# A change to a kernel

A Trainium2 kernel in Tile. Each change is traced through the code before it is run; then its result is given, and at the end why.

## The kernel

This version passes the check below.

~~~python
import math
from contextlib import ExitStack
import numpy as np
import concourse.bass as bass
import concourse.tile as tile
from concourse import mybir
from concourse._compat import with_exitstack
from concourse.masks import make_identity
F32 = mybir.dt.float32
I32 = mybir.dt.int32
AF = mybir.ActivationFunctionType
ALU = mybir.AluOpType
PSUM = bass.MemoryType.PSUM
DRAM = bass.MemoryType.DRAM
P = 128
MAGIC = 12582912.0
MAGIC12 = 3072.0
TWO_PI = 6.283185
INV_2PI = 1.0 / (2.0 * math.pi)
INV_2PI_HI = round(INV_2PI * 2**14) / 2**14
INV_2PI_LO = INV_2PI - INV_2PI_HI
LN2_HI = round(math.log(2.0) * 2**14) / 2**14
LN2_LO = math.log(2.0) - LN2_HI
LOG2E = 1.0 / math.log(2.0)
DRE, FHI, FLO, PHI, AMP, NAMPX, LR, LI = range(8)
NPAR = 8
Q = 128
SEGS = (1024, 1024)
TP = 4
ATAN = [
    c / (4 * math.pi)
    for c in (
        0.9999993329,
        -0.3332985605,
        0.1994653599,
        -0.1390853351,
        0.0964200441,
        -0.0559098861,
        0.0218612288,
        -0.0040540580,
    )
]
def _weave(*chains):
    chains = list(chains)
    while chains:
        for chain in list(chains):
            if chain in chains and next(chain, chain) is chain:
                chains = [c for c in chains if c is not chain]
            yield
def _exp(V, out, x, k, ki):
    V.tensor_scalar(x, x, -87.0, 88.0, ALU.max, ALU.min)
    yield
    V.tensor_scalar(k, x, LOG2E, MAGIC, ALU.mult, ALU.add)
    yield
    V.tensor_scalar(k, k, MAGIC, None, ALU.subtract)
    yield
    V.scalar_tensor_tensor(x, k, -LN2_HI, x, ALU.mult, ALU.add)
    yield
    V.scalar_tensor_tensor(x, k, -LN2_LO, x, ALU.mult, ALU.add)
    yield
    V.tensor_scalar(out, x, 1.0 / math.factorial(8), None, ALU.mult)
    yield
    V.tensor_scalar(ki, k, 127.0, float(2**23), ALU.add, ALU.mult)
    for d in range(7, 0, -1):
        V.scalar_tensor_tensor(out, out, 1.0 / math.factorial(d), x, ALU.add, ALU.mult)
        yield
    V.scalar_tensor_tensor(out, out, 1.0, ki.bitcast(F32), ALU.add, ALU.mult)
    yield
class _Parameters:
    def __init__(self, nc, pool, psp, ptab, wk, ident, log_dt, c_in, log_a_real, a_imag):
        self.nc, self.V, self.psp, self.ptab, self.wk, self.ident = nc, nc.vector, psp, ptab, wk, ident
        N = self.N = a_imag.shape[1]
        self.pool = pool
        self.logs = self.new("logs", N + 1)
        nc.scalar.dma_start(self.logs[:, 0:1], log_dt.rearrange("(h o) -> h o", o=1))
        nc.scalar.dma_start(self.logs[:, 1 : N + 1], log_a_real)
        self.aim = self.new("aim")
        nc.scalar.dma_start(self.aim, a_imag)
        self.cc = pool.tile([P, N, 2], F32, tag="cc", name="cc")
        nc.scalar.dma_start(self.cc, c_in)
        self.exps = self.new("exps", N + 1)
        self.dre, self.dim = self.new("dre"), self.new("dim")
        self.fhi, self.flo = self.new("fhi"), self.new("flo")
        self.turns = pool.tile([P, 2, 2, N], F32, tag="turns", name="turns")
        self.trig = pool.tile([P, 2, 2, N], F32, tag="trig", name="trig")
        self.half = self.new("half")
        self.em, self.mag, self.den = self.new("em"), self.new("mag"), self.new("den")
        self.ar, self.ai = self.new("ar"), self.new("ai")
        self.gr, self.gi = self.new("gr"), self.new("gi")
        self.phi = pool.tile([P, 2, N], F32, tag="phi", name="phi")
        self.turn1 = pool.tile([P, 2, N], F32, tag="turn1", name="turn1")
    def new(self, name, n=None, dtype=F32):
        return self.pool.tile([P, n or self.N], dtype, tag=name, name=name)
    def rates(self):
        N, V = self.N, self.V
        yield from _exp(V, self.exps, self.logs, self.new("xl_k", N + 1), self.new("xl_ki", N + 1, I32))
        dt = self.exps[:, 0:1]
        V.tensor_scalar(self.dim, self.aim, dt, None, ALU.mult)
        yield
        V.tensor_scalar(self.dre, self.exps[:, 1 : N + 1], dt, -1.0, ALU.mult, ALU.mult)
        yield
    def frequencies(self):
        V, dim, fhi, flo, turns = self.V, self.dim, self.fhi, self.flo, self.turns
        hi, lo = self.new("hi"), self.new("lo")
        tk = self.pool.tile([P, 2, self.N], F32, tag="tk", name="tk")
        V.tensor_scalar(lo, dim, 4097.0, None, ALU.mult)
        yield
        V.tensor_scalar(fhi, dim, INV_2PI, MAGIC12, ALU.mult, ALU.add)
        V.tensor_tensor(hi, lo, dim, ALU.subtract)
        yield
        V.tensor_scalar(fhi, fhi, MAGIC12, None, ALU.subtract)
        V.tensor_tensor(hi, lo, hi, ALU.subtract)
        yield
        V.tensor_scalar(turns[:, 0, 0, :], fhi, 1.0, None, ALU.mult)
        V.tensor_scalar(turns[:, 0, 1, :], fhi, float(Q), None, ALU.mult)
        V.tensor_tensor(lo, dim, hi, ALU.subtract)
        yield
        V.scalar_tensor_tensor(flo, hi, INV_2PI_HI, fhi, ALU.mult, ALU.subtract)
        V.tensor_scalar(tk, turns[:, 0], MAGIC, MAGIC, ALU.add, ALU.subtract)
        yield
        V.scalar_tensor_tensor(flo, lo, INV_2PI_HI, flo, ALU.mult, ALU.add)
        V.tensor_tensor(turns[:, 0], turns[:, 0], tk, ALU.subtract)
        yield
        V.scalar_tensor_tensor(flo, dim, INV_2PI_LO, flo, ALU.mult, ALU.add)
        yield
        for i, steps in enumerate((1.0, float(Q))):
            V.scalar_tensor_tensor(turns[:, 0, i, :], flo, steps, turns[:, 0, i, :], ALU.mult, ALU.add)
        yield
        V.tensor_scalar(tk, turns[:, 0], MAGIC, MAGIC, ALU.add, ALU.subtract)
        yield
        V.tensor_tensor(turns[:, 0], turns[:, 0], tk, ALU.subtract)
        yield
        V.tensor_scalar(turns[:, 1], turns[:, 0], 0.25, None, ALU.add)
        yield
        V.tensor_scalar(tk, turns[:, 1], MAGIC, MAGIC, ALU.add, ALU.subtract)
        yield
        V.tensor_tensor(turns[:, 1], turns[:, 1], tk, ALU.subtract)
        yield
    def sines(self):
        self.nc.scalar.activation(self.trig, self.turns, AF.Sin, scale=TWO_PI)
        self.nc.scalar.activation(self.half, self.turns[:, 0, 0, :], AF.Sin, scale=TWO_PI / 2)
    def decays(self):
        V, x, em = self.V, self.new("x"), self.em
        V.tensor_scalar(x, self.dre, -32.0, 1.0 / 64, ALU.max, ALU.mult)
        yield
        V.tensor_scalar(em, x, 1.0 / math.factorial(9), None, ALU.mult)
        yield
        for d in range(8, 0, -1):
            V.scalar_tensor_tensor(em, em, 1.0 / math.factorial(d), x, ALU.add, ALU.mult)
            yield
        for _ in range(6):
            V.scalar_tensor_tensor(em, em, 2.0, em, ALU.add, ALU.mult)
            yield
    def inverse(self):
        V, are, aim = self.V, self.exps[:, 1 : self.N + 1], self.aim
        big, tmp, ar, ai, den = self.new("big"), self.new("tmp0"), self.ar, self.ai, self.den
        V.scalar_tensor_tensor(big, aim, -1.0, aim, ALU.mult, ALU.max)
        yield
        V.tensor_tensor(big, big, are, ALU.max)
        yield
        V.reciprocal(big, big)
        yield
        V.scalar_tensor_tensor(ar, are, -1.0, big, ALU.mult, ALU.mult)
        V.tensor_tensor(ai, aim, big, ALU.mult)
        yield
        V.tensor_tensor(den, ar, ar, ALU.mult)
        V.tensor_tensor(tmp, ai, ai, ALU.mult)
        yield
        V.tensor_tensor(den, den, tmp, ALU.add)
        yield
        V.reciprocal(den, den)
        yield
        V.tensor_tensor(den, den, big, ALU.mult)
        yield
    def decay_of_chunk(self):
        arg = self.new("arg")
        self.V.tensor_scalar(arg, self.dre, float(Q), None, ALU.mult)
        yield
        yield from _exp(self.V, self.mag, arg, self.new("xm_k"), self.new("xm_ki", None, I32))
    def gains(self):
        V, trig, half, em = self.V, self.trig, self.half, self.em
        zr, zi, nr, ni = self.new("zr"), self.new("zi"), self.new("nr"), self.new("ni")
        t1, t2, gr, gi = self.new("t1"), self.new("t2"), self.gr, self.gi
        V.tensor_tensor(half, half, half, ALU.mult)
        V.tensor_tensor(zr, em, trig[:, 1, 0, :], ALU.mult)
        V.scalar_tensor_tensor(zi, em, 1.0, trig[:, 0, 0, :], ALU.add, ALU.mult)
        V.scalar_tensor_tensor(zr, half, -2.0, zr, ALU.mult, ALU.add)
        cr, ci = self.cc[:, :, 0], self.cc[:, :, 1]
        V.tensor_tensor(t1, ci, zi, ALU.mult)
        V.tensor_tensor(ni, cr, zi, ALU.mult)
        V.tensor_tensor(nr, cr, zr, ALU.mult)
        V.tensor_tensor(t2, ci, zr, ALU.mult)
        V.tensor_tensor(nr, nr, t1, ALU.subtract)
        V.tensor_tensor(ni, ni, t2, ALU.add)
        V.tensor_tensor(gr, nr, self.ar, ALU.mult)
        V.tensor_tensor(t2, nr, self.ai, ALU.mult)
        V.tensor_tensor(t1, ni, self.ai, ALU.mult)
        V.tensor_tensor(gi, ni, self.ar, ALU.mult)
        V.tensor_tensor(gr, gr, t1, ALU.add)
        V.tensor_tensor(gi, gi, t2, ALU.subtract)
        V.tensor_tensor(gr, gr, self.den, ALU.mult)
        V.tensor_tensor(gi, gi, self.den, ALU.mult)
        yield
    def phases(self):
        V, gr, gi, phi = self.V, self.gr, self.gi, self.phi[:, 0, :]
        a, b, z, zz = self.new("a"), self.new("b"), self.new("z"), self.new("zz")
        sw, neg = self.new("sw"), self.new("neg")
        V.scalar_tensor_tensor(a, gr, -1.0, gr, ALU.mult, ALU.max)
        V.scalar_tensor_tensor(b, gi, -1.0, gi, ALU.mult, ALU.max)
        yield
        V.tensor_tensor(z, a, b, ALU.max)
        V.tensor_tensor(sw, b, a, ALU.is_gt)
        yield
        V.tensor_scalar(z, z, 1e-30, None, ALU.max)
        V.tensor_tensor(a, a, b, ALU.min)
        yield
        V.reciprocal(z, z)
        yield
        V.tensor_tensor(z, z, a, ALU.mult)
        yield
        V.tensor_tensor(zz, z, z, ALU.mult)
        V.tensor_scalar(neg, gr, 0.0, None, ALU.is_lt)
        yield
        V.tensor_scalar(phi, zz, ATAN[7], None, ALU.mult)
        yield
        for d in range(6, 0, -1):
            V.scalar_tensor_tensor(phi, phi, ATAN[d], zz, ALU.add, ALU.mult)
            yield
        V.scalar_tensor_tensor(phi, phi, ATAN[0], z, ALU.add, ALU.mult)
        yield
        for mirror, at in ((sw, 0.125), (neg, 0.25)):
            V.tensor_scalar(a, phi, -2.0, at, ALU.mult, ALU.add)
            yield
            V.tensor_tensor(a, a, mirror, ALU.mult)
            yield
            V.tensor_tensor(phi, phi, a, ALU.add)
            yield
        V.tensor_scalar(a, gi, 0.0, -2.0, ALU.is_lt, ALU.mult)
        yield
        V.scalar_tensor_tensor(phi, a, 1.0, phi, ALU.add, ALU.mult)
        yield
        V.tensor_scalar(self.phi[:, 1, :], phi, 0.25, None, ALU.add)
        yield
    def phase_sines(self):
        self.nc.scalar.activation(self.turn1, self.phi, AF.Sin, scale=TWO_PI)
    def sizes(self):
        V, gr, gi = self.V, self.gr, self.gi
        sin, cos = self.turn1[:, 0, :], self.turn1[:, 1, :]
        self.wr, self.wi = self.new("wr"), self.new("wi")
        p, q, self.amp = self.new("p"), self.new("q"), self.new("amp")
        V.tensor_tensor(p, sin, sin, ALU.mult)
        V.tensor_tensor(q, sin, cos, ALU.mult)
        yield
        V.tensor_scalar(p, p, -4.0, 2.0, ALU.mult, ALU.add)
        V.scalar_tensor_tensor(q, q, 4.0, gi, ALU.mult, ALU.mult)
        yield
        V.tensor_tensor(p, p, gr, ALU.mult)
        yield
        V.tensor_tensor(self.amp, p, q, ALU.add)
        yield
        V.tensor_tensor(self.wr, self.amp, cos, ALU.mult)
        V.scalar_tensor_tensor(self.wi, self.amp, -1.0, sin, ALU.mult, ALU.mult)
        yield
    def steps_of_chunk(self):
        self.lr, self.li = self.new("lr"), self.new("li")
        self.V.tensor_tensor(self.lr, self.mag, self.trig[:, 1, 1, :], ALU.mult)
        self.V.tensor_tensor(self.li, self.mag, self.trig[:, 0, 1, :], ALU.mult)
        yield
    def spread(self, name, *rows):
        N, V = self.N, self.V
        out = self.pool.tile([P, 4, 2, N], F32, tag=name, name=name)
        for i, (src, scale) in enumerate(rows):
            V.tensor_scalar(out[:, i], src.unsqueeze(1).to_broadcast([P, 2, N]), scale, None, ALU.mult)
        return out
    def lay(self, name, rows, n, to, swapped=None):
        ps = self.psp.tile([P, 4, P], F32, tag="tr", name=name, bufs=2)
        for k in range(n):
            self.nc.tensor.transpose(ps[:, k, :], rows[:, k].rearrange("p a n -> p (a n)"), self.ident)
        for f in range(2):
            lanes = slice(f * self.N, (f + 1) * self.N)
            got = ps[lanes, 0:n, :].rearrange("p k (j f d) -> p f k j d", f=2, d=2)
            self.V.tensor_copy(to(lanes, f, n), got[:, f])
            if swapped is not None:
                self.V.tensor_copy(to(lanes, f, n)[:, swapped], got[:, 1 - f, swapped])
    def row(self, r0):
        return lambda lanes, f, n: self.ptab[lanes, r0 : r0 + n, :].rearrange("p k (j d) -> p k j d", d=2)
    def weight(self, lanes, f, n):
        return self.wk[lanes, 0:n, :, f].rearrange("p k (j d) -> p k j d", d=2)
@with_exitstack
def cond_resid_ssm_kernel(
    ctx: ExitStack,
    tc: tile.TileContext,
    x: bass.AP,
    cond: bass.AP,
    length: bass.AP,
    weights: bass.AP,
    log_dt: bass.AP,
    c_in: bass.AP,
    log_a_real: bass.AP,
    a_imag: bass.AP,
    d_in: bass.AP,
    out: bass.AP,
):
    nc = tc.nc
    ctx.enter_context(tc.manual_schedule())
    B, C, L = x.shape
    S = weights.shape[0]
    N = a_imag.shape[1]
    NS = len(SEGS)
    SL = SEGS[0]
    HL = SL // 2
    KK = HL // Q
    NQ = 2 * KK
    BK = 512
    NP = C // 2
    GP = 8 // KK
    NG = NP // GP
    CG = 2 * GP
    NT = NP // TP
    NE = Q + 1
    KP = 2 * Q
    assert sum(SEGS) == L and set(SEGS) == {SL} and KK == 4
    assert C == P == Q and B == P // 2 and N == P // 2 and TP * Q == BK
    const = ctx.enter_context(tc.tile_pool(name="const", bufs=1))
    tab = ctx.enter_context(tc.tile_pool(name="tab", bufs=1))
    big = ctx.enter_context(tc.tile_pool(name="big", bufs=10))
    s0 = ctx.enter_context(tc.tile_pool(name="s0", bufs=9))
    dram = ctx.enter_context(tc.tile_pool(name="dram", bufs=1, space=DRAM))
    psp = ctx.enter_context(tc.tile_pool(name="psp", bufs=1, space=PSUM))
    scr = [dram.tile([P, C, HL], F32, tag=f"scr{s}", name=f"scr{s}") for s in range(NS)]
    kpad = dram.tile([C, KP], F32, tag="kpad", name="kpad")
    btd = dram.tile([NG, P, GP * 4 * N], F32, tag="btd", name="btd")
    carry = dram.tile([NP, P, 2, B], F32, tag="carry", name="carry")
    rowid = const.tile([P, B], I32, tag="rowid", name="rowid")
    ident = const.tile([P, P], F32, tag="ident", name="ident")
    ptab = const.tile([P, NPAR, NP], F32, tag="ptab", name="ptab")
    wk = const.tile([P, 2, NP, 2], F32, tag="wk", name="wk")
    drow = const.tile([2, NP], F32, tag="drow", name="drow")
    quarter = const.tile([P, 1], F32, tag="quarter", name="quarter")
    steps = const.tile([P, NE], F32, tag="steps", name="steps")
    mask = const.tile([P, NS, HL], I32, tag="mask", name="mask")
    xbs, w1s = {}, {}
    BT = 2
    QB = SL // BK
    AHEAD = 9
    WAHEAD = 7
    w_rows = weights.rearrange("s c d -> (s c) d")
    def fetch(s, n):
        xbs[s, n] = big.tile([P, BT, SL], F32, tag="x", name=f"xb_{s}_{n}")
        src = x[n * BT : (n + 1) * BT, :, s * SL : (s + 1) * SL]
        nc.sync.dma_start(xbs[s, n], src.rearrange("b c t -> c b t"))
    def weigh(s, b):
        w1s[s, b] = s0.tile([P, C], F32, tag="w1", name=f"w1_{s}_{b}")
        nc.gpsimd.indirect_dma_start(
            out=w1s[s, b],
            out_offset=None,
            in_=w_rows,
            in_offset=bass.IndirectOffsetOnAxis(ap=rowid[:, b : b + 1], axis=0),
        )
    def add_one(s, b):
        nc.vector.tensor_tensor(w1s[s, b], w1s[s, b], ident, ALU.add)
    def project(s, b, q, ps, n_banks=1):
        n, r = divmod(b, BT)
        own = xbs[s, n][:, r, :]
        for k in range(n_banks):
            cols = slice((q + k) * BK, (q + k + 1) * BK)
            nc.tensor.matmul(ps[:, k], w1s[s, b], own[:, cols], start=True, stop=True)
        cols = slice(q * BK, (q + n_banks) * BK)
        nc.scalar.copy(own[:, cols], ps.rearrange("p k t -> p (k t)"))
        if q + n_banks == QB:
            to = scr[s].rearrange("(f b) c t -> b c f t", f=2)[b]
            nc.scalar.dma_start(to, own.rearrange("c (f t) -> c f t", f=2))
            del w1s[s, b]
            if r == BT - 1:
                del xbs[s, n]
    ADD = 4
    def batch0(b):
        if b % BT == 0 and b // BT + AHEAD < B // BT:
            fetch(0, b // BT + AHEAD)
        if b + WAHEAD < B:
            weigh(0, b + WAHEAD)
        if b + ADD < B:
            add_one(0, b + ADD)
        project(0, b, 0, psp.tile([P, QB, BK], F32, tag="y", name=f"p0_0_{b}", bufs=2), QB)
    V = nc.vector
    es = [tab.tile([P, TP, 2, NE], F32, tag=f"e{g}", name=f"e_{g}") for g in range(NT)]
    def par_of(row, g, i):
        return ptab[:, row, g * TP + i : g * TP + i + 1]
    def exps(g):
        for i in range(TP):
            nc.scalar.activation(es[g][:, i, 0, :], steps, AF.Exp, scale=par_of(DRE, g, i))
    with tc.tile_pool(name="setup", bufs=1) as setup:
        ci = setup.tile([P, B], I32, tag="ci", name="ci")
        nc.sync.dma_start(ci, cond.rearrange("(o b) -> o b", o=1).to_broadcast([P, B]))
        par = _Parameters(nc, setup, psp, ptab, wk, ident, log_dt, c_in, log_a_real, a_imag)
        chi = setup.tile([P, 1], I32, tag="chi", name="chi")
        chf = setup.tile([P, 1], F32, tag="chf", name="chf")
        nc.gpsimd.iota(chi, [[0, 1]], base=0, channel_multiplier=1)
        make_identity(nc, ident)
        for n in range(AHEAD):
            fetch(0, n)
        cf = setup.tile([P, B], F32, tag="cf", name="cf")
        ck = setup.tile([P, B], F32, tag="ck", name="ck")
        V.tensor_copy(chf, chi)
        V.memset(quarter, math.pi / 2)
        V.memset(wk, 0.0)
        zero = setup.tile([P, Q], F32, tag="zero", name="zero")
        V.memset(zero, 0.0)
        V.tensor_copy(cf, ci)
        V.tensor_scalar(ck, cf, 0.0, float(S), ALU.is_lt, ALU.mult)
        V.tensor_tensor(cf, cf, ck, ALU.add)
        V.tensor_scalar(cf, cf, 0.0, float(S - 1), ALU.max, ALU.min)
        V.tensor_scalar(cf, cf, float(C), chf, ALU.mult, ALU.add)
        V.tensor_copy(rowid, cf)
        for b in range(WAHEAD):
            weigh(0, b)
        li = setup.tile([P, 1], I32, tag="li", name="li")
        with nc.allow_non_contiguous_dma(reason="128 gains and 64 lengths"):
            nc.scalar.dma_start(
                drow.rearrange("c (j d) -> c j d", d=2), d_in.rearrange("(j c d) -> c j d", c=2, d=2)
            )
            for f in range(2):
                nc.scalar.dma_start(li[f * B : (f + 1) * B, :], length.rearrange("(b o) -> b o", o=1))
        nc.scalar.dma_start(kpad[:, Q:KP], zero)
        stepi = setup.tile([P, NE], I32, tag="stepi", name="stepi")
        ti = setup.tile([P, HL], I32, tag="ti", name="ti")
        nc.gpsimd.iota(stepi, [[-1, NE]], base=Q, channel_multiplier=0)
        nc.gpsimd.iota(ti, [[1, HL]], base=0, channel_multiplier=0)
        def run(chain, n=None):
            for _ in chain if n is None else zip(range(n), chain):
                pass
        lf = setup.tile([P, 1], F32, tag="lf", name="lf")
        tf = setup.tile([P, HL], F32, tag="tf", name="tf")
        def masks():
            V.tensor_scalar(drow, drow, 1.0, None, ALU.add)
            V.tensor_copy(lf, li)
            V.tensor_copy(steps, stepi)
            yield
            V.tensor_copy(tf, ti)
            yield
            V.tensor_scalar(tf[B:P], tf[B:P], float(HL), None, ALU.add)
            yield
            for s in range(NS):
                if s:
                    V.tensor_scalar(tf, tf, float(SL), None, ALU.add)
                    yield
                V.tensor_scalar(mask[:, s, :], tf, lf, None, ALU.is_lt)
                yield
        run(par.rates())
        freq = par.frequencies()
        others = _weave(par.decays(), par.decay_of_chunk(), par.inverse())
        for b in range(ADD):
            run(_weave(freq, others), 8)
            add_one(0, b)
        run(freq)
        rows = par.spread("rows1", (par.dre, 1.0), (par.fhi, 1.0), (par.flo, 1.0))
        run(others, 12)
        for b in range(3):
            batch0(b)
        par.sines()
        run(others)
        batch0(3)
        par.lay("ppar_1", rows, 3, par.row(DRE))
        run(par.gains())
        phases = _weave(par.phases(), masks(), par.steps_of_chunk())
        for b in range(4, 10):
            batch0(b)
            run(phases, 12)
            if b >= 6:
                exps(b - 6)
        run(phases)
        rows = par.spread("rows2", (par.phi[:, 0, :], 1.0))
        par.phase_sines()
        par.lay("ppar_2", rows, 1, par.row(PHI))
        run(par.sizes())
        batch0(10)
        rows = par.spread("rows3", (par.amp, 1.0), (par.amp, -1.0), (par.lr, 1.0), (par.li, 1.0))
        batch0(11)
        par.lay("ppar_3", rows, 4, par.row(AMP), swapped=1)
        rows = par.spread("rows4", (par.wr, 1.0), (par.wi, 1.0))
        par.lay("ppar_4", rows, 2, par.weight)
    ts, ks = {}, {}
    tmp = tc.tile_pool(name="tmp", bufs=1)
    tmps = tmp.__enter__()
    def angles(g):
        t = ts[g] = tmps.tile([P, 2, TP, NE], F32, tag="t", name=f"t_{g}", bufs=4)
        a, r = t[:, 0], t[:, 1]
        for i in range(TP):
            V.tensor_scalar(a[:, i, :], steps, par_of(FHI, g, i), None, ALU.mult)
            yield
        V.tensor_scalar(r, a, MAGIC, MAGIC, ALU.add, ALU.subtract)
        yield
        V.tensor_tensor(a, a, r, ALU.subtract)
        yield
        for i in range(TP):
            V.tensor_scalar(r[:, i, :], steps, par_of(FLO, g, i), par_of(PHI, g, i), ALU.mult, ALU.add)
            yield
        V.tensor_tensor(a, a, r, ALU.add)
        yield
        V.tensor_scalar(r, a, MAGIC, MAGIC, ALU.add, ALU.subtract)
        yield
        V.tensor_tensor(a, a, r, ALU.subtract)
        yield
        V.scalar_tensor_tensor(r, a, -1.0, a, ALU.mult, ALU.max)
        later(2, sines, g)
        if g % 4 == 3 and g + 1 < NT:
            for k in range(4):
                later(2 + (k + 1) // 2, exps, g + 1 + k)
        yield
    def sines(g):
        nc.scalar.activation(ts[g][:, 0], ts[g][:, 0], AF.Sin, scale=TWO_PI)
        nc.scalar.activation(ts[g][:, 1], ts[g][:, 1], AF.Sin, bias=quarter, scale=-TWO_PI)
    def products(g):
        V.tensor_tensor(es[g][:, :, 1, :], ts[g][:, 0], es[g][:, :, 0, :], ALU.mult)
        yield
        V.tensor_tensor(es[g][:, :, 0, :], ts[g][:, 1], es[g][:, :, 0, :], ALU.mult)
        del ts[g]
        for lag, step in ((1, lags), (2, keep_lags), (4, gain_lags), (6, store_lags)):
            later(lag, step, g)
        yield
    def lags(g):
        pk = ks[g] = psp.tile([2, TP, Q], F32, tag="tr", name=f"pk_{g}", bufs=2)
        for i in range(TP):
            for part in range(2):
                w = wk[:, part, g * TP + i, :]
                nc.tensor.matmul(pk[:, i, :], w, es[g][:, i, part, 1:NE], start=(part == 0), stop=(part == 1))
    def keep_lags(g):
        krow = tmps.tile([2, TP, Q], F32, tag="krow", name=f"krow_{g}", bufs=3)
        nc.scalar.copy(krow, ks[g])
        ks[g] = krow
    def gain_lags(g):
        last = ks[g][:, :, Q - 1]
        V.tensor_tensor(last, last, drow[:, g * TP : (g + 1) * TP], ALU.add)
    def store_lags(g):
        h0 = 2 * g * TP
        nc.gpsimd.dma_start(kpad[h0 : h0 + 2 * TP, 0:Q].rearrange("(p c) q -> c p q", c=2), ks.pop(g))
    SPAN = 28
    pieces = [(s, b, q) for s in range(1, NS) for b in range(B) for q in range(QB)]
    FILL = 12
    begun = told = added = done = 0
    def due(i):
        return min(len(pieces), FILL + (len(pieces) - FILL) * (i + 1) // SPAN)
    def some(n):
        nonlocal done
        for s, b, q in pieces[done : done + n]:
            project(s, b, q, psp.tile([P, 1, BK], F32, tag="tr", name=f"p0_{s}_{b}_{q}", bufs=2))
            done += 1
    def fetches(n):
        nonlocal begun
        while begun < min(n + BT * QB, len(pieces)):
            fetch(pieces[begun][0], pieces[begun][1] // BT)
            begun += BT * QB
    def weights_for(n):
        nonlocal told
        while told < min(n, len(pieces)):
            weigh(*pieces[told][:2])
            told += QB
    def add_ones(n):
        nonlocal added
        while added < min(n, len(pieces)):
            add_one(*pieces[added][:2])
            added += QB
    plan = {}
    def later(lag, step, g):
        plan.setdefault(now + lag, []).append((step, g))
    def tables():
        for g in range(NT + 2):
            if g < NT:
                yield from angles(g)
            elif g > NT:
                yield from [None] * 12
            if g >= 2:
                yield from products(g - 2)
    making = tables()
    for now in range(12, B + 7):
        if now < B:
            batch0(now)
        for step, g in plan.pop(now, ()):
            step(g)
        for _ in range(6):
            next(making, None)
        if now == 60:
            fetches(FILL)
            weights_for(FILL)
    assert not plan and next(making, None) is None
    tmp.__exit__(None, None, None)
    s1 = ctx.enter_context(tc.tile_pool(name="s1", bufs=2))
    xs, us, ss, bts, tts, ys = {}, {}, {}, {}, {}, {}
    half = [slice(0, B), slice(B, P)]
    NI = NS * NG
    def seg(i):
        return divmod(i, NG)
    def load(i):
        s, g = seg(i)
        xs[i] = big.tile([P, CG, HL], F32, tag="x", name=f"x_{i}")
        nc.sync.dma_start(xs[i], scr[s][:, g * CG : (g + 1) * CG, :])
    def toeplitz(i):
        s, g = seg(i)
        tts[i] = s1.tile([P, CG, Q], F32, tag="tt", name=f"tt_{i}")
        row = kpad[g * CG : (g + 1) * CG, :]
        nc.gpsimd.dma_start(tts[i], bass.AP(row.tensor, row.offset, [[1, P], [KP, CG], [1, Q]]))
    def input_weights(i):
        s, g = seg(i)
        bts[i] = s1.tile([P, GP, 4, N], F32, tag="bt", name=f"bt_{i}")
        if s > 0:
            nc.sync.dma_start(bts[i].rearrange("p d k m -> p (d k m)"), btd[g])
            return
        pb = psp.tile([P, GP, 4, N], F32, tag="tr", name=f"pb_{i}", bufs=2)
        for d in range(GP):
            pair = g * GP + d
            for part in range(2):
                to = pb[:, d, part : 4 - part : 3 - 2 * part, :]
                nc.tensor.transpose(to, es[pair // TP][:, pair % TP, part, 1:NE], ident)
        nc.scalar.copy(bts[i], pb)
    def keep_weights(i):
        s, g = seg(i)
        if s == 0 and NS > 1:
            nc.sync.dma_start(btd[g], bts[i].rearrange("p d k m -> p (d k m)"))
    def channel(n):
        return n % 2 * 2 + n // 2
    def turn(i, n):
        c = channel(n)
        u = s1.tile([P, KK, P], F32, tag="u", name=f"u_{i}_{n}", bufs=CG + 2)
        tr = psp.tile([P, KK, P], F32, tag="tr", name=f"tr_{i}_{n}", bufs=2)
        for k in range(KK):
            nc.tensor.transpose(tr[:, k, :], xs[i][:, c, k * Q : (k + 1) * Q], ident)
        nc.scalar.copy(u, tr)
        us[i, n] = u
    def states(i):
        s, g = seg(i)
        ss[i] = s1.tile([P, GP, 3, KK + 1, 2, B], F32, tag="s", name=f"s_{i}", bufs=2)
        first = ss[i][:, :, :, 0, 0, :]
        if s == 0:
            nc.gpsimd.memset(first, 0.0)
        else:
            for d in range(GP):
                nc.gpsimd.dma_start(first[:, d, 0:2], carry[g * GP + d])
    def inputs(i, n):
        s, g = seg(i)
        d, c = divmod(n, 2)
        nv = BK - B if s == NS - 1 else BK
        v = psp.tile([P, BK], F32, tag="v", name=f"v_{i}_{n}", bufs=2)
        w = bts[i][:, d, 2 * c : 2 * c + 2, :].rearrange("p k m -> p (k m)")
        nc.tensor.matmul(v[:, 0:nv], w, us[i, n].rearrange("p k r -> p (k r)")[:, 0:nv], start=True, stop=True)
        for part, row in ((0, AMP), (1, NAMPX)):
            lanes = half[c ^ part]
            own = ss[i][half[c], d, part, 1:, :, :].rearrange("p k f b -> p (k f b)")
            amp = ptab[lanes, row, g * GP + d : g * GP + d + 1]
            nc.scalar.activation(own[:, 0:nv], v[lanes, 0:nv], AF.Copy, scale=amp)
    def scan(i, lo, hi):
        s, g = seg(i)
        st = ss[i]
        def times(row, new, src, own, d):
            pair = g * GP + d
            factor = ptab[:, row, pair : pair + 1]
            nc.vector.scalar_tensor_tensor(new[:, d, 0:2], src, factor, own[:, d, 0:2], ALU.mult, ALU.add)
        for m in range(max(lo, 1 if s == 0 else 0), min(hi, NQ if s < NS - 1 else NQ - 1)):
            f, k = divmod(m, KK)
            old, own = st[:, :, :, k, f, :], st[:, :, :, k + 1, f, :]
            new = st[:, :, :, 0, 1, :] if m == KK - 1 else own
            for d in range(GP):
                times(LR, new, old[:, d, 0:2], own, d)
                if d == 0:
                    nc.vector.tensor_scalar(old[:, :, 2], old[:, :, 0], -1.0, None, ALU.mult)
            for d in range(GP):
                times(LI, new, old[:, d, 1:3], new, d)
    def carry_on(i):
        s, g = seg(i)
        if s < NS - 1:
            for d in range(GP):
                nc.gpsimd.dma_start(carry[g * GP + d], ss[i][:, d, 0:2, KK, 1, :])
    def inside(i, n):
        if n % 2 == 0:
            ys[i, n // 2] = psp.tile([P, 2, KK, Q], F32, tag="y", name=f"y_{i}_{n}", bufs=2)
        y = ys[i, n // 2][:, n % 2]
        u = us.pop((i, n))
        for k in range(KK):
            nc.tensor.matmul(
                y[:, k, :], u[:, k, :], tts[i][:, n, :], start=(k == 0), stop=False, skip_group_check=True
            )
    def outputs(i, d):
        s, g = seg(i)
        pair = g * GP + d
        st = ss[i]
        e = es[pair // TP]
        for k in range(KK):
            for part in range(2):
                for c in range(2):
                    nc.tensor.matmul(
                        ys[i, d][:, c, k, :],
                        st[half[c], d, part, k, :, :].rearrange("p f b -> p (f b)"),
                        e[half[c], pair % TP, part, 0:Q],
                        start=False,
                        stop=(part == 1),
                        skip_group_check=True,
                    )
        keep_k = mask[:, s, :].rearrange("r (k t) -> r k t", k=KK)
        nc.vector.copy_predicated(
            xs[i][:, d::2, :].rearrange("r c (k t) -> r c k t", k=KK),
            keep_k.unsqueeze(1).to_broadcast([P, 2, KK, Q]),
            ys.pop((i, d))[:, :, :, ::-1],
        )
    def store(i):
        s, g = seg(i)
        for f in range(2):
            t0 = s * SL + f * HL
            nc.sync.dma_start(out[:, g * CG : (g + 1) * CG, t0 : t0 + HL], xs[i][half[f]])
        del xs[i]
    def iteration(i):
        nxt = i + 1 < NI
        if i + 2 < NI and seg(i + 2)[0] > 0:
            input_weights(i + 2)
        if i + 3 < NI:
            load(i + 3)
        fetches(due(i + 1))
        weights_for(due(i + 2))
        if nxt:
            toeplitz(i + 1)
            if seg(i + 1)[0] == 0:
                input_weights(i + 1)
            states(i + 1)
        quota = due(i) - done
        for n in range(CG):
            if nxt:
                turn(i + 1, n)
            if nxt and n > 0:
                inputs(i + 1, n - 1)
            if i >= 0:
                inside(i, n)
            some(quota * (n + 1) // CG - quota * n // CG)
        if i > 0:
            store(i - 1)
        if i >= 0:
            carry_on(i)
        if nxt:
            inputs(i + 1, CG - 1)
            keep_weights(i + 1)
            add_ones(due(i + 1))
            scan(i + 1, 0, 2 if seg(i + 1)[0] == 0 else 1)
        for d in range(GP):
            if i >= 0:
                outputs(i, d)
            if nxt and d == 0:
                scan(i + 1, 2, 3) if seg(i + 1)[0] == 0 else scan(i + 1, 1, 2)
        if nxt:
            scan(i + 1, 3 if seg(i + 1)[0] == 0 else 2, NQ)
    add_ones(FILL)
    load(0)
    load(1)
    some(8)
    for i in range(-1, NI):
        iteration(i)
    store(NI - 1)
_INS = [
    "x",
    "itok_B_0_15",
    "itok_B_78_3631",
    "L0_cond_weights",
    "L1_cond_log_dt",
    "L1_cond_C",
    "L1_cond_log_A_real",
    "L1_cond_A_imag",
    "L1_cond_D",
]
def kernel(**inputs):
    import concourse.bacc as bacc
    from concourse.bass_utils import run_bass_kernel_spmd
    nc = bacc.Bacc("TRN2", target_bir_lowering=False, num_devices=1)
    arrays, args = {}, []
    for name in _INS:
        a = np.ascontiguousarray(inputs[name])
        arrays[f"in_{name}_dram"] = a
        args.append(nc.dram_tensor(f"in_{name}_dram", a.shape, mybir.dt.from_np(a.dtype), kind="ExternalInput").ap())
    shape = arrays["in_x_dram"].shape
    args.append(nc.dram_tensor("out_0_dram", shape, F32, kind="ExternalOutput").ap())
    with tile.TileContext(nc) as tc:
        cond_resid_ssm_kernel(tc, *args)
    r = run_bass_kernel_spmd(nc, [arrays], core_ids=[0])
    return r.results[0]["out_0_dram"]
~~~

## The check

Each version is built for the chip and then run in the instruction-level simulator with its race detector on. The run must end, and the outputs must be finite and agree with the reference within bounds. A version can fail by a data race, a semaphore race, a deadlock, NaN or inf, wrong values, a read of memory that it has not written, or a refusal by the build. The simulator fills memory that was never written with NaN and refuses most reads of bytes that still belong to an earlier tile. Tile gives a tile its slot at its first write; tiles of one tag take their slots in the order in which the code first writes them, while other ready work may be reordered; a deadlock over slots is found when the kernel is built.

## Change 1, to the kernel above

~~~diff
--- before.py
+++ after.py
@@ -22,8 +22,9 @@
 LN2_HI = round(math.log(2.0) * 2**14) / 2**14
 LN2_LO = math.log(2.0) - LN2_HI
 LOG2E = 1.0 / math.log(2.0)
-DRE, FHI, FLO, PHI, AMP, NAMPX, LR, LI = range(8)
-NPAR = 8
+DRE, FHI, FLO, PHI = range(4)
+AMP, NAMPX, LR, LI = range(4)
+NPAR = 4
 Q = 128
 SEGS = (1024, 1024)
 TP = 4
@@ -67,8 +68,8 @@
     V.scalar_tensor_tensor(out, out, 1.0, ki.bitcast(F32), ALU.add, ALU.mult)
     yield
 class _Parameters:
-    def __init__(self, nc, pool, psp, ptab, wk, ident, log_dt, c_in, log_a_real, a_imag):
-        self.nc, self.V, self.psp, self.ptab, self.wk, self.ident = nc, nc.vector, psp, ptab, wk, ident
+    def __init__(self, nc, pool, psp, wk, ident, log_dt, c_in, log_a_real, a_imag):
+        self.nc, self.V, self.psp, self.wk, self.ident = nc, nc.vector, psp, wk, ident
         N = self.N = a_imag.shape[1]
         self.pool = pool
         self.logs = self.new("logs", N + 1)
@@ -282,8 +283,8 @@
             self.V.tensor_copy(to(lanes, f, n), got[:, f])
             if swapped is not None:
                 self.V.tensor_copy(to(lanes, f, n)[:, swapped], got[:, 1 - f, swapped])
-    def row(self, r0):
-        return lambda lanes, f, n: self.ptab[lanes, r0 : r0 + n, :].rearrange("p k (j d) -> p k j d", d=2)
+    def row(self, table, r0):
+        return lambda lanes, f, n: table[lanes, r0 : r0 + n, :].rearrange("p k (j d) -> p k j d", d=2)
     def weight(self, lanes, f, n):
         return self.wk[lanes, 0:n, :, f].rearrange("p k (j d) -> p k j d", d=2)
 @with_exitstack
@@ -321,44 +322,35 @@
     KP = 2 * Q
     assert sum(SEGS) == L and set(SEGS) == {SL} and KK == 4
     assert C == P == Q and B == P // 2 and N == P // 2 and TP * Q == BK
+    I8 = mybir.dt.uint8
     const = ctx.enter_context(tc.tile_pool(name="const", bufs=1))
     tab = ctx.enter_context(tc.tile_pool(name="tab", bufs=1))
     big = ctx.enter_context(tc.tile_pool(name="big", bufs=10))
-    s0 = ctx.enter_context(tc.tile_pool(name="s0", bufs=9))
+    s0 = ctx.enter_context(tc.tile_pool(name="s0", bufs=4))
     dram = ctx.enter_context(tc.tile_pool(name="dram", bufs=1, space=DRAM))
     psp = ctx.enter_context(tc.tile_pool(name="psp", bufs=1, space=PSUM))
     scr = [dram.tile([P, C, HL], F32, tag=f"scr{s}", name=f"scr{s}") for s in range(NS)]
     kpad = dram.tile([C, KP], F32, tag="kpad", name="kpad")
     btd = dram.tile([NG, P, GP * 4 * N], F32, tag="btd", name="btd")
     carry = dram.tile([NP, P, 2, B], F32, tag="carry", name="carry")
-    rowid = const.tile([P, B], I32, tag="rowid", name="rowid")
+    ci = const.tile([1, B], I32, tag="ci", name="ci")
+    wres = const.tile([P, S, C], F32, tag="wres", name="wres")
     ident = const.tile([P, P], F32, tag="ident", name="ident")
     ptab = const.tile([P, NPAR, NP], F32, tag="ptab", name="ptab")
-    wk = const.tile([P, 2, NP, 2], F32, tag="wk", name="wk")
-    drow = const.tile([2, NP], F32, tag="drow", name="drow")
-    quarter = const.tile([P, 1], F32, tag="quarter", name="quarter")
-    steps = const.tile([P, NE], F32, tag="steps", name="steps")
-    mask = const.tile([P, NS, HL], I32, tag="mask", name="mask")
+    mask = const.tile([P, NS, HL], I8, tag="mask", name="mask")
     xbs, w1s = {}, {}
     BT = 2
     QB = SL // BK
     AHEAD = 9
-    WAHEAD = 7
-    w_rows = weights.rearrange("s c d -> (s c) d")
+    WAHEAD = 3
     def fetch(s, n):
         xbs[s, n] = big.tile([P, BT, SL], F32, tag="x", name=f"xb_{s}_{n}")
         src = x[n * BT : (n + 1) * BT, :, s * SL : (s + 1) * SL]
         nc.sync.dma_start(xbs[s, n], src.rearrange("b c t -> c b t"))
     def weigh(s, b):
         w1s[s, b] = s0.tile([P, C], F32, tag="w1", name=f"w1_{s}_{b}")
-        nc.gpsimd.indirect_dma_start(
-            out=w1s[s, b],
-            out_offset=None,
-            in_=w_rows,
-            in_offset=bass.IndirectOffsetOnAxis(ap=rowid[:, b : b + 1], axis=0),
-        )
-    def add_one(s, b):
-        nc.vector.tensor_tensor(w1s[s, b], w1s[s, b], ident, ALU.add)
+        at = nc.gpsimd.value_load(ci[:, b : b + 1], min_val=0, max_val=S - 1)
+        nc.gpsimd.tensor_copy(w1s[s, b], wres[:, bass.ds(at, 1), :].rearrange("p s d -> p (s d)"))
     def project(s, b, q, ps, n_banks=1):
         n, r = divmod(b, BT)
         own = xbs[s, n][:, r, :]
@@ -373,45 +365,46 @@
             del w1s[s, b]
             if r == BT - 1:
                 del xbs[s, n]
-    ADD = 4
     def batch0(b):
         if b % BT == 0 and b // BT + AHEAD < B // BT:
             fetch(0, b // BT + AHEAD)
         if b + WAHEAD < B:
             weigh(0, b + WAHEAD)
-        if b + ADD < B:
-            add_one(0, b + ADD)
         project(0, b, 0, psp.tile([P, QB, BK], F32, tag="y", name=f"p0_0_{b}", bufs=2), QB)
     V = nc.vector
     es = [tab.tile([P, TP, 2, NE], F32, tag=f"e{g}", name=f"e_{g}") for g in range(NT)]
     def par_of(row, g, i):
-        return ptab[:, row, g * TP + i : g * TP + i + 1]
+        return gtab[:, row, g * TP + i : g * TP + i + 1]
     def exps(g):
         for i in range(TP):
             nc.scalar.activation(es[g][:, i, 0, :], steps, AF.Exp, scale=par_of(DRE, g, i))
+    early = tc.tile_pool(name="early", bufs=1)
+    earlies = early.__enter__()
+    gtab = earlies.tile([P, NPAR, NP], F32, tag="gtab", name="gtab")
+    wk = earlies.tile([P, 2, NP, 2], F32, tag="wk", name="wk")
+    drow = earlies.tile([2, NP], F32, tag="drow", name="drow")
+    quarter = earlies.tile([P, 1], F32, tag="quarter", name="quarter")
+    steps = earlies.tile([P, NE], F32, tag="steps", name="steps")
     with tc.tile_pool(name="setup", bufs=1) as setup:
-        ci = setup.tile([P, B], I32, tag="ci", name="ci")
-        nc.sync.dma_start(ci, cond.rearrange("(o b) -> o b", o=1).to_broadcast([P, B]))
-        par = _Parameters(nc, setup, psp, ptab, wk, ident, log_dt, c_in, log_a_real, a_imag)
-        chi = setup.tile([P, 1], I32, tag="chi", name="chi")
-        chf = setup.tile([P, 1], F32, tag="chf", name="chf")
-        nc.gpsimd.iota(chi, [[0, 1]], base=0, channel_multiplier=1)
+        craw = setup.tile([1, B], I32, tag="craw", name="craw")
+        nc.scalar.dma_start(craw, cond.rearrange("(o b) -> o b", o=1))
+        nc.sync.dma_start(wres, weights.rearrange("s c d -> c s d"))
+        par = _Parameters(nc, setup, psp, wk, ident, log_dt, c_in, log_a_real, a_imag)
         make_identity(nc, ident)
         for n in range(AHEAD):
             fetch(0, n)
-        cf = setup.tile([P, B], F32, tag="cf", name="cf")
-        ck = setup.tile([P, B], F32, tag="ck", name="ck")
-        V.tensor_copy(chf, chi)
+        cf = setup.tile([1, B], F32, tag="cf", name="cf")
+        ck = setup.tile([1, B], F32, tag="ck", name="ck")
         V.memset(quarter, math.pi / 2)
         V.memset(wk, 0.0)
         zero = setup.tile([P, Q], F32, tag="zero", name="zero")
         V.memset(zero, 0.0)
-        V.tensor_copy(cf, ci)
+        V.tensor_copy(cf, craw)
         V.tensor_scalar(ck, cf, 0.0, float(S), ALU.is_lt, ALU.mult)
         V.tensor_tensor(cf, cf, ck, ALU.add)
         V.tensor_scalar(cf, cf, 0.0, float(S - 1), ALU.max, ALU.min)
-        V.tensor_scalar(cf, cf, float(C), chf, ALU.mult, ALU.add)
-        V.tensor_copy(rowid, cf)
+        V.tensor_copy(ci, cf)
+        V.tensor_tensor(wres, wres, ident.unsqueeze(1).to_broadcast([P, S, C]), ALU.add)
         for b in range(WAHEAD):
             weigh(0, b)
         li = setup.tile([P, 1], I32, tag="li", name="li")
@@ -449,9 +442,7 @@
         run(par.rates())
         freq = par.frequencies()
         others = _weave(par.decays(), par.decay_of_chunk(), par.inverse())
-        for b in range(ADD):
-            run(_weave(freq, others), 8)
-            add_one(0, b)
+        run(_weave(freq, others), 32)
         run(freq)
         rows = par.spread("rows1", (par.dre, 1.0), (par.fhi, 1.0), (par.flo, 1.0))
         run(others, 12)
@@ -460,7 +451,7 @@
         par.sines()
         run(others)
         batch0(3)
-        par.lay("ppar_1", rows, 3, par.row(DRE))
+        par.lay("ppar_1", rows, 3, par.row(gtab, DRE))
         run(par.gains())
         phases = _weave(par.phases(), masks(), par.steps_of_chunk())
         for b in range(4, 10):
@@ -471,12 +462,12 @@
         run(phases)
         rows = par.spread("rows2", (par.phi[:, 0, :], 1.0))
         par.phase_sines()
-        par.lay("ppar_2", rows, 1, par.row(PHI))
+        par.lay("ppar_2", rows, 1, par.row(gtab, PHI))
         run(par.sizes())
         batch0(10)
         rows = par.spread("rows3", (par.amp, 1.0), (par.amp, -1.0), (par.lr, 1.0), (par.li, 1.0))
         batch0(11)
-        par.lay("ppar_3", rows, 4, par.row(AMP), swapped=1)
+        par.lay("ppar_3", rows, 4, par.row(ptab, AMP), swapped=1)
         rows = par.spread("rows4", (par.wr, 1.0), (par.wi, 1.0))
         par.lay("ppar_4", rows, 2, par.weight)
     ts, ks = {}, {}
@@ -537,7 +528,7 @@
     SPAN = 28
     pieces = [(s, b, q) for s in range(1, NS) for b in range(B) for q in range(QB)]
     FILL = 12
-    begun = told = added = done = 0
+    begun = told = done = 0
     def due(i):
         return min(len(pieces), FILL + (len(pieces) - FILL) * (i + 1) // SPAN)
     def some(n):
@@ -555,11 +546,6 @@
         while told < min(n, len(pieces)):
             weigh(*pieces[told][:2])
             told += QB
-    def add_ones(n):
-        nonlocal added
-        while added < min(n, len(pieces)):
-            add_one(*pieces[added][:2])
-            added += QB
     plan = {}
     def later(lag, step, g):
         plan.setdefault(now + lag, []).append((step, g))
@@ -584,6 +570,7 @@
             weights_for(FILL)
     assert not plan and next(making, None) is None
     tmp.__exit__(None, None, None)
+    early.__exit__(None, None, None)
     s1 = ctx.enter_context(tc.tile_pool(name="s1", bufs=2))
     xs, us, ss, bts, tts, ys = {}, {}, {}, {}, {}, {}
     half = [slice(0, B), slice(B, P)]
@@ -735,7 +722,6 @@
         if nxt:
             inputs(i + 1, CG - 1)
             keep_weights(i + 1)
-            add_ones(due(i + 1))
             scan(i + 1, 0, 2 if seg(i + 1)[0] == 0 else 1)
         for d in range(GP):
             if i >= 0:
@@ -744,7 +730,6 @@
                 scan(i + 1, 2, 3) if seg(i + 1)[0] == 0 else scan(i + 1, 1, 2)
         if nxt:
             scan(i + 1, 3 if seg(i + 1)[0] == 0 else 2, NQ)
-    add_ones(FILL)
     load(0)
     load(1)
     some(8)
~~~

### Trace

1. The hunks in order.
- Row constants: `DRE, FHI, FLO, PHI = range(4)` and `AMP, NAMPX, LR, LI = range(4)`, with `NPAR = 4`.
- `_Parameters` loses `ptab`, and `row` takes a table.
- Pools: `s0` goes from 9 to 4 slots of tag `w1`. New const tiles are `ci` [1,B] and `wres` [P,S,C]. `mask` becomes uint8. `WAHEAD` goes from 7 to 3.
- `weigh`: the indirect DMA becomes `value_load` plus a GpSimd `tensor_copy` out of `wres`. `add_one` goes.
- New pool `early`: `gtab`, `wk`, `drow`, `quarter`, `steps`.
- Setup: `craw` is loaded, `wres` is loaded, and ident is added once to all of `wres`.
- The `lay` calls name `gtab` or `ptab`. `early.__exit__` follows `tmp.__exit__`. All `add_ones` calls go.

2. Are the tables written under the names that are read? `par.row(gtab, DRE)` with n=3 writes rows 0 to 2, and `par.row(gtab, PHI)` writes row 3. `par_of` reads `gtab` with DRE, FHI, FLO and PHI. `par.row(ptab, AMP)` with n=4 writes rows 0 to 3, and `inputs` and `scan` read AMP, NAMPX, LR and LI from `ptab`. `exps` first runs at b=6, after `ppar_1`. Closed.

3. Are the weights right? `wres` holds weights[s][c][d] at partition c, slot s. `ident.unsqueeze(1).to_broadcast([P, S, C])` adds the diagonal in each s. Row clamping gives 0..S-1, the same index as before without the factor C and the partition number. The add is traced before the first `weigh`, so the copies depend on it. `make_identity` is traced before the add. The values close.

4. Legality. The copy is SBUF to SBUF on GpSimd with no PSUM operand, and its partitions come from dim 0. `ci` is on partition 0 and is written by `V.tensor_copy(ci, cf)`. The uint8 mask is written by `is_lt` (0 or 1) and read only by `copy_predicated`. The Trainium skill does not say which mask dtypes that takes; no printed line contradicts uint8.

5. Space. S is not printed, so the total cannot be formed exactly. With S=16, `wres` is 8192 B. Tables `es` are 16×4128 = 66048, `big` 81920. The `s1` pool is 4096 (tt) + 4096 (bt) + 12288 (u) + 30720 (s) = 51200. Const is 8192+512+1024+1024+256 = 11008, and `s0` is 2048. The sum is 212224 against about 208 KiB (about 212800), so it fits at that S. No finding for other S.

6. Lifetime of `early`. The last readers are `lags` (wk), `gain_lags` (drow), `angles` (gtab and steps) and `sines` (quarter), all before `early.__exit__`. The pools nest: early, setup closed, tmp closed, early closed. Closed.

7. The 4 `w1` slots in segment 0. At `batch0(b)`, `weigh(0, b+3)` is traced with b, b+1 and b+2 live, making 4 in all. It takes the slot of b-1, whose matmuls are traced earlier. Closed.

8. At now=60, `weights_for(12)` traces six weighs, 1_0 to 1_5, while 61, 62 and 63 are live. Nine live tiles matched the old `bufs=9`; now there are 4. Tile 1_4 needs 1_0's slot, freed by `project(1,0,·)` in `some(8)`. GpSimd stalls there. What lies behind it? `tables` takes 28+224+2+14 = 268 steps at 6 per trip, so `products(15)` ends at now=56 and `store_lags(15)` falls at 62. `keep_lags(15)` ran at 58, before which 3 `krow` slots suffice. `some(8)` needs the x tiles (sync) and "tr" banks, neither waiting on that store. With engines advancing separately, PE reaches `some(8)` and GpSimd resumes. A slot order bound to whole program order would stop already here.

9. Iteration i=-1: done=8, due(1)=20, so weighs run up to 1_9, which needs 1_5 finished, i.e. pieces 10 and 11. The quota is due(-1)-8 = 4, so pieces 8 to 11 are projected in this same iteration. GpSimd then goes on to `toeplitz(0)` and `states(0)`. PE does not read `tts[0]` until iteration 0. The state activations write blocks 1 onward, disjoint from the memset of block 0. This one resolves, with no margin.

10. Later trips: due(i) = 12 + 116(i+1)//28 gives, from i=-1: 12, 16, 20, 24, 28, 32, 36, 41, 45. Iteration i traces T = ceil(due(i+2)/2) weighs in total, and the last one needs 2(T-4) pieces projected.
- i=0: T=12, needs 16, and due(0)=16.
- i=1: needs 20, has 20.
- i=2: needs 24, has 24.
- i=3: needs 28, has 28.
- i=4: due(6)=41, T=21, needs 34, while due(4)=32.
So `weigh(1,20)` in iteration 4 waits for pieces 32 and 33, batch 16, projected only in iteration 5.

11. Who waits behind it? In iteration 4 the GpSimd order is `weights_for(due(i + 2))`, then `toeplitz(i + 1)` = `nc.gpsimd.dma_start(tts[5], ...)`, then `states(5)`. In iteration 5 the PE order at n=0 is `turn(6,0)`, then `inside(5,0)`, which reads `tts[5]`, and only then `some(...)`. MATMULs start and complete in program order, as the Trainium skill's TensorE page states. So `inside(5,0)` waits for the DMA behind the copy of 1_20. That copy waits for the matmul of piece 33, which stands behind `inside(5,0)`. This is a cycle.

12. Can it be avoided? Yes, for instance if the Toeplitz DMA is moved ahead of the copy on the GpSimd queue. The kernel enters `tc.manual_schedule()`, whose code is not printed. If it keeps each engine's written order, the cycle stands. The old code had 9 slots and an asynchronous gather: in iteration 4, T-9 = 12 batches needed 24 pieces, already done by then, so no cycle arose.

13. Weighing. Values, tables and lifetimes close; space is tight but plausible. The fault met first is over `w1` slots: `bufs=4` against `weights_for(due(i + 2))`, reached at iteration 4 at the latest under per-engine order, and already at now=60 under a stricter order. The forecast is a slot deadlock, found by the build. The remaining doubt is reordering on GpSimd.

Verdict before the run: it deadlocks (chance of passing: 17 in 100).

### Result

The version deadlocked.

~~~text
DeadlockException: Deadlock detected!
Tile w1_1_20_3082 (needed by I-3092, InstTensorCopy from kernel.py::353) is waiting for a slot of tag 'w1' of pool 's0' (bufs=4); all of that tag's slots are held by w1_1_16_2873, w1_1_17_2884, w1_1_18_3060, w1_1_19_3071.
If the tiles on a line above must be live at the same time, raise bufs= for their tag or give some of them another tag.
  line 761, in kernel: with tile.TileContext(nc) as tc:
~~~

## Trying a fix

Steps 10 and 11 found it: w1_1_20 in the message is `weigh(1,20)` of iteration 4, and the four holders w1_1_16 to w1_1_19 are the `bufs=4` slots. The repair tried here bounds the lookahead `due(i + 2)` so each reused slot's pieces precede `inside(i + 1, 0)`.

~~~diff
--- before.py
+++ after.py
@@ -701,5 +701,5 @@
             load(i + 3)
         fetches(due(i + 1))
-        weights_for(due(i + 2))
+        weights_for(due(i + 1))
         if nxt:
             toeplitz(i + 1)
~~~

With `due(i + 1)`, twice the weighs is at most due(i)+6, so reuse needs at most due(i)-2 pieces: 26 against due(4)=32 in iteration 4. Every piece of iteration i+1 still has its weigh traced before it. The six weighs at now=60 keep their order, which the scheduler got past. No space is added. Left are faults the deadlock may have hidden: the space total, the 128 `value_load` registers and the uint8 mask; these make the main doubt. Chance of passing: 75 in 100.

The patched version passed the check.

The run confirms the shorter lookahead with `bufs=4` kept; the patched version was not run on a chip. It cures the fault for the check and gives up one iteration of weight lookahead. The forecast's "26 against due(4)=32" is wrong: due(5)=36 gives 18 weighs, so 28 pieces. `weights_for(FILL)` at `now == 60` still runs beyond four slots; it passed.

## Why change 1 failed

The rule comes from the message and the code: a new `w1` tile waits for the last reader of the tile whose slot it takes, and that reader must not wait on GpSimd work queued behind the new tile's copy. The message names only the slots; the rest of the cycle is read from the code.

In the first kernel nine slots protected these lines: the tile that stalled here needed only batch 11, already projected.

On a chip. The build stops while the instructions are being ordered, so no program exists and nothing reaches a chip.

The trace in hindsight. The forecast of a slot deadlock was right, and steps 10 and 11 decided it: their recount holds, and the message names the tile that step 10 named.

Step 12 rested on `manual_schedule`, whose code is not printed. The result settles that no reordering saved the build. It also settles the doubt of steps 8 and 13 about a stricter order: the build got past the six weighs at `now == 60`.

Step 5 took S=16 as a guess. The patched version keeps these pools and passed, so the space fits at the S of the check, and the uint8 mask of step 4 passed too. No second fault showed.

To carry over. When a change cuts a tag's `bufs`, recount every prefetch of that tag, in later loops too: for each new tile find the last reader of the tile whose slot it takes, and check that this reader does not wait on work queued behind the new tile's write.
